# Placement of the softmax row-sum, normalisation and output-projection steps in the attention schedule, relative to the value products

A Trainium2 kernel in raw Bass, reviewed for correctness before it was run.

## The reference

~~~python
import numpy as np
import jax
import jax.numpy as jnp
def _softmax(x, axis=-1):
    return jax.nn.softmax(x, axis=axis)
def _gelu(x):
    return jax.nn.gelu(x, approximate=True)
def _silu(x):
    return jax.nn.silu(x)
def _sigmoid(x):
    return jax.nn.sigmoid(x)
def _layernorm(x, axis=-1, eps=1e-05):
    m = jnp.mean(x, axis=axis, keepdims=True)
    v = jnp.var(x, axis=axis, keepdims=True)
    return (x - m) / jnp.sqrt(v + eps)
def _scatter_add(tgt, idx, src, axis=0):
    return tgt.at[idx].add(src)
def _segment_sum(src, seg, n):
    return jax.ops.segment_sum(src, seg, n)
kernel_name = 'mk_adaln_d1_jaxref_r8_b6ec93'
def setup_inputs(seed: int=0):
    np.random.seed(seed)
    _w = jnp.asarray
    def _L0_attn_setup():
        import jax, jax.numpy as jnp
        import numpy as np
        EMB = 128
        NQ = 16
        NKV = 4
        D = 64
        B, S = (1, 256)
        ROPE_BASE = 10000.0
        def _rotary(t):
            d = t.shape[-1]
            inv_freq = 1.0 / ROPE_BASE ** (jnp.arange(0, d, 2, dtype=jnp.float32) / d)
            pos = jnp.arange(t.shape[1], dtype=jnp.float32)
            ang = pos[:, None] * inv_freq[None, :]
            cos = jnp.concatenate([jnp.cos(ang), jnp.cos(ang)], axis=-1)[None, :, None, :]
            sin = jnp.concatenate([jnp.sin(ang), jnp.sin(ang)], axis=-1)[None, :, None, :]
            x1, x2 = (t[..., :d // 2], t[..., d // 2:])
            t_rot = jnp.concatenate([-x2, x1], axis=-1)
            return t * cos + t_rot * sin
        key = jax.random.key(seed)
        ks = jax.random.split(key, 5)
        std = 0.02
        return {'x': jax.random.normal(ks[0], (B, S, EMB), jnp.float32), 'Wq': jax.random.normal(ks[1], (EMB, NQ * D), jnp.float32) * std, 'bq': jnp.zeros((NQ * D,), jnp.float32), 'Wk': jax.random.normal(ks[2], (EMB, NKV * D), jnp.float32) * std, 'bk': jnp.zeros((NKV * D,), jnp.float32), 'Wv': jax.random.normal(ks[3], (EMB, NKV * D), jnp.float32) * std, 'bv': jnp.zeros((NKV * D,), jnp.float32), 'Wo': jax.random.normal(ks[4], (NQ * D, EMB), jnp.float32) * std, 'bo': jnp.zeros((EMB,), jnp.float32)}
    _L0_attn_in = _L0_attn_setup()
    def _L0_ffn_setup():
        import jax, jax.numpy as jnp
        import numpy as np
        W_SCALE = 0.02
        TOP_K = 2
        key = jax.random.key(seed)
        ks = jax.random.split(key, 5)
        B, S, H, I, E = (2, 128, 128, 512, 8)
        return {'x': jax.random.normal(ks[0], (B, S, H), dtype=jnp.float32), 'gate': jax.random.normal(ks[1], (H, E), dtype=jnp.float32) * W_SCALE, 'experts_w1': jax.random.normal(ks[2], (E, H, I), dtype=jnp.float32) * W_SCALE, 'experts_w2': jax.random.normal(ks[3], (E, I, H), dtype=jnp.float32) * W_SCALE, 'experts_w3': jax.random.normal(ks[4], (E, H, I), dtype=jnp.float32) * W_SCALE}
    _L0_ffn_in = _L0_ffn_setup()
    _L0_c = _w((lambda *s: np.random.randn(*s).astype(np.float32) * 0.05)(1, 128))
    _L0_wmod = _w((lambda *s: np.random.randn(*s).astype(np.float32) * 0.05)(128, 6 * 128) * 128 ** (-0.5))
    _d = {'L0_attn_x': _L0_attn_in['x'], 'L0_attn_Wq': _L0_attn_in['Wq'], 'L0_attn_bq': _L0_attn_in['bq'], 'L0_attn_Wk': _L0_attn_in['Wk'], 'L0_attn_bk': _L0_attn_in['bk'], 'L0_attn_Wv': _L0_attn_in['Wv'], 'L0_attn_bv': _L0_attn_in['bv'], 'L0_attn_Wo': _L0_attn_in['Wo'], 'L0_attn_bo': _L0_attn_in['bo'], 'L0_ffn_gate': _L0_ffn_in['gate'], 'L0_ffn_experts_w1': _L0_ffn_in['experts_w1'], 'L0_ffn_experts_w2': _L0_ffn_in['experts_w2'], 'L0_ffn_experts_w3': _L0_ffn_in['experts_w3'], 'L0_c': _L0_c, 'L0_wmod': _L0_wmod}
    _x0 = _d['L0_attn_x']
    _d['L0_attn_x'] = jax.random.normal(jax.random.fold_in(jax.random.key(seed), 1), (1, 2048, 128), dtype=_x0.dtype)
    del _x0
    return _d
def reference(L0_attn_x, L0_attn_Wq, L0_attn_bq, L0_attn_Wk, L0_attn_bk, L0_attn_Wv, L0_attn_bv, L0_attn_Wo, L0_attn_bo, L0_ffn_gate, L0_ffn_experts_w1, L0_ffn_experts_w2, L0_ffn_experts_w3, L0_c, L0_wmod):
    def _L0_attn_ref(x, Wq, bq, Wk, bk, Wv, bv, Wo, bo):
        import jax, jax.numpy as jnp
        import numpy as np
        EMB = 128
        NQ = 16
        NKV = 4
        D = 64
        B, S = (1, 256)
        ROPE_BASE = 10000.0
        def _rotary(t):
            d = t.shape[-1]
            inv_freq = 1.0 / ROPE_BASE ** (jnp.arange(0, d, 2, dtype=jnp.float32) / d)
            pos = jnp.arange(t.shape[1], dtype=jnp.float32)
            ang = pos[:, None] * inv_freq[None, :]
            cos = jnp.concatenate([jnp.cos(ang), jnp.cos(ang)], axis=-1)[None, :, None, :]
            sin = jnp.concatenate([jnp.sin(ang), jnp.sin(ang)], axis=-1)[None, :, None, :]
            x1, x2 = (t[..., :d // 2], t[..., d // 2:])
            t_rot = jnp.concatenate([-x2, x1], axis=-1)
            return t * cos + t_rot * sin
        b, s, _ = x.shape
        g = NQ // NKV
        q = (x @ Wq + bq).reshape(b, s, NQ, D)
        k = (x @ Wk + bk).reshape(b, s, NKV, D)
        v = (x @ Wv + bv).reshape(b, s, NKV, D)
        q = _rotary(q)
        k = _rotary(k)
        qg = q.reshape(b, s, NKV, g, D)
        scale = 1.0 / jnp.sqrt(jnp.float32(D))
        logits = jnp.einsum('bqhgd,bkhd->bhgqk', qg, k) * scale
        causal = jnp.tril(jnp.ones((s, s), bool))
        logits = jnp.where(causal, logits, jnp.float32(-1e+30))
        w = jax.nn.softmax(logits, axis=-1)
        out = jnp.einsum('bhgqk,bkhd->bqhgd', w, v).reshape(b, s, NQ * D)
        return out @ Wo + bo
    def _L0_ffn_ref(x, gate, experts_w1, experts_w2, experts_w3):
        import jax, jax.numpy as jnp
        import numpy as np
        W_SCALE = 0.02
        TOP_K = 2
        E = experts_w1.shape[0]
        router_logits = jnp.einsum('bsh,he->bse', x, gate)
        routing_weights, selected = jax.lax.top_k(router_logits, TOP_K)
        routing_weights = jax.nn.softmax(routing_weights, axis=-1)
        onehot = jax.nn.one_hot(selected, E, dtype=x.dtype)
        tok_w = jnp.einsum('bsk,bske->bse', routing_weights, onehot)
        g = jnp.einsum('bsh,ehi->ebsi', x, experts_w1)
        u = jnp.einsum('bsh,ehi->ebsi', x, experts_w3)
        hid = jax.nn.silu(g) * u
        eo = jnp.einsum('ebsi,eih->ebsh', hid, experts_w2)
        out = jnp.einsum('ebsh,bse->bsh', eo, tok_w)
        return out
    x = L0_attn_x
    mod = (_silu(L0_c) @ L0_wmod).reshape(L0_c.shape[0], 6, 1, -1)
    sa, ca, ga, sb, cb, gb = (mod[:, 0], mod[:, 1], mod[:, 2], mod[:, 3], mod[:, 4], mod[:, 5])
    ga = (2 * (ga >= 0) - 1) * jnp.maximum(jnp.abs(ga), 0.25)
    gb = (2 * (gb >= 0) - 1) * jnp.maximum(jnp.abs(gb), 0.25)
    h = _layernorm(x, axis=-1) * (1 + ca) + sa
    x = x + ga * _L0_attn_ref(h, L0_attn_Wq, L0_attn_bq, L0_attn_Wk, L0_attn_bk, L0_attn_Wv, L0_attn_bv, L0_attn_Wo, L0_attn_bo)
    h = _layernorm(x, axis=-1) * (1 + cb) + sb
    x = x + gb * _L0_ffn_ref(h, L0_ffn_gate, L0_ffn_experts_w1, L0_ffn_experts_w2, L0_ffn_experts_w3)
    return x
_drawn_inputs = setup_inputs
def setup_inputs(seed=0):
    import zlib
    import numpy as np
    out = dict(_drawn_inputs(seed))
    spreads = {'L0_attn_bq': (0.0, 0.8),
     'L0_attn_bk': (0.0, 0.8),
     'L0_attn_bv': (0.0, 0.536),
     'L0_attn_bo': (0.0, 0.323)}
    factors = {'L0_attn_Wq': 8.0,
     'L0_attn_Wk': 8.0,
     'L0_attn_Wv': 8.0,
     'L0_attn_Wo': 3.813,
     'L0_ffn_gate': 8.0,
     'L0_ffn_experts_w1': 8.0,
     'L0_ffn_experts_w2': 8.0,
     'L0_ffn_experts_w3': 8.0}
    for name, (base, spread) in spreads.items():
        noise = np.random.default_rng([zlib.crc32(name.encode()), seed]).standard_normal(out[name].shape)
        drawn = base * np.exp(spread * noise) if base else spread * noise
        out[name] = jnp.asarray(drawn.astype(out[name].dtype))
    for name, factor in factors.items():
        out[name] = (out[name] * factor).astype(out[name].dtype)
    return out
~~~

## The kernel before

This version passed the check below.

Parts that the change does not touch are left out, as marked.

~~~python
from contextlib import ExitStack
import numpy as np
import concourse.bass as bass
from concourse import mybir
ALU = mybir.AluOpType
ACT = mybir.ActivationFunctionType
AX = mybir.AxisListType
F32 = mybir.dt.float32
F32R = mybir.dt.float32r
BF16 = mybir.dt.bfloat16
P = 128
BANK = 512
HEAD = 64
HALF = HEAD // 2
LN_EPS = 1e-5
GATE_FLOOR = 0.25
MASKED = -1e30
FAR = 3e38
ROPE_BASE = 10000.0
def rotary_tables(tokens):
    inv_freq = (1.0 / np.float32(ROPE_BASE) ** (np.arange(0, HEAD, 2, dtype=np.float32) / np.float32(HEAD)))
    angle = np.arange(tokens, dtype=np.float32)[:, None] * inv_freq.astype(np.float32)[None, :]
    cos, sin = np.cos(angle).astype(np.float32), np.sin(angle).astype(np.float32)
    return cos, np.concatenate([-sin, sin], 1)
def by_partition(table):
    return np.ascontiguousarray(table.reshape(-1, P, table.shape[1]).transpose(1, 0, 2).reshape(P, -1))
def constants(tokens):
    cos, sin = rotary_tables(tokens)
    row, col = np.arange(P)[:, None], np.arange(P)[None, :]
    return {
        "k_cos": by_partition(cos),
        "k_sin": by_partition(sin),
        "k_ident": np.eye(P, dtype=np.float32),
        "k_causal": np.stack([np.where(col <= row, 0.0, MASKED), np.where(row <= col, 0.0, MASKED)], 1)
        .astype(np.float32),
    }
def block_kernel(nc, x_in, Wq, bq, Wk, bk, Wv, bv, Wo, bo, gate, w1, w2, w3, c, wmod,
                 cos, sin, ident_in, causal_in, out):
    T, E = x_in.shape[1], x_in.shape[2]
    GROUPS = Wk.shape[1] // HEAD
    QH = Wq.shape[1] // HEAD // GROUPS
    PAIRS = QH // 2
    TILES = T // P
    QK = (QH + 1) * HEAD
    QKV = QK + HEAD
    NX, INNER = w1.shape[0], w1.shape[2]
    IT = INNER // P
    SLOT_TILES = 2 * TILES + NX - 1
    SLOT_QUADS, Y_ROWS = 4, 16
    ROW = E + 4
    W_FIRST, W_STEP, FIRST, TOKEN = range(E, ROW)
    Y_SPACE = 3 * T + SLOT_TILES * P
    TB = BANK // P
    SCORE_BANKS, RING_BANKS, KEY_SLOTS = 2, 4, 5
    CHUNKS = TILES // TB
    LEAD = 2 * TB
    EARLY, EARLY_LOWS, LOW_ROWS = TILES - TB, 6, 9
    EARLY_SLOTS = (2 * EARLY * P - NX * (P - 1) + P - 1) // P // TB * TB
    SCALE = float(HEAD) ** -0.5
    assert E == P and SCALE == 0.125 and QH == 4
    PAIR_STEPS = range(CHUNKS * PAIRS)
    N_J = CHUNKS * PAIRS
    LAST = GROUPS * N_J - 1
    def together(J, q, r):
        return q == J % N_J // PAIRS and 2 * (TB - r) <= TB
    def score_step(J, q, r, m):
        return "s", J, q, r, 0 if together(J, q, r) else m
    def weight(x):
        if x[0] in ("s", "max"):
            _, J, m, t, b = x if x[0] == "max" else (x[0], x[1], x[4], x[3], x[2])
            part = 1.0 if b < J % N_J // PAIRS else ((t + 1) if x[0] == "max" else (TB - t)) / TB
            if x[0] == "s" and together(J, b, t):
                part *= 2
            return part * (3.78 if x[0] == "max" else 2.0)
        if x[0] == "gap":
            return x[1]
        return {"pv": 2.1, "qmax": 1.5, "proj": 3.0, "low": 3.0, "qk": 3.5, "poolsum": 0.01, "maxed": 0.25,
                "diagsum": 3.3, "quadsum": 0.01, "sum": 2.8, "rowsum": 12.6, "norm": 2.8, "modulation": 0.01, "norm_x": 0.01, "turn_x": 2.0,
                "out": 8.0, "ln_stats": 1.0, "ln_scale": 1.0, "ln_turn": 2.0, "ln_dev": 0.01, "router": 4.0, "route_exp": 0.01, "count": 4.0, "rowpart": 0.01, "send": 1.0,
                "weights": 1.0}[x[0]]
    def maxima(J, m):
        return [("max", J, m, t, b) for t in range(TB) for b in range(J % N_J // PAIRS + 1)] + [("maxed", J, m)]
    def max_steps(J):
        first, second = maxima(J, 0), maxima(J, 1)
        return first + second[:3] + [("qmax", J, 0)] + second[3:]
    def parts(ch):
        i = ch * TB
        return [("proj", i), ("proj", i + 1), ("low", i), ("proj", i + 2), ("low", i + 1), ("proj", i + 3),
                ("low", i + 2), ("low", i + 3)]
    def turned(ch):
        return [("qk", ch * TB + t) for t in range(TB)]
    def tail_steps(J):
        steps = [("sum", J, m, piece) for m in range(2) for piece in range(3)]
        steps += [("rowsum", J), ("norm", J)]
        return steps + ([("out", J // PAIRS)] if J % PAIRS == PAIRS - 1 else [])
    def diag_steps(J):
        if J // PAIRS == CHUNKS - 1:
            return [("diagsum", J, m, part) for m in range(2) for part in range(2)]
        return [("poolsum", J, m, J // PAIRS) for m in range(2)]
    main = []
    starts, pending = [], []
    for J in PAIR_STEPS:
        starts.append(len(main))
        for q in range(J // PAIRS + 1):
            for r in range(TB):
                main += [("s", J, q, r, 0)] + [("s", J, q, r, 1)] * (not together(J, q, r))
                if q < J // PAIRS and r % 2 == 0:
                    main.append(("gap", 2.1 * len(pending)))
                else:
                    main += pending
                    pending = []
                if r == (1 if q < J // PAIRS else 0) and q > 1:
                    if q < CHUNKS - 1:
                        main += [("poolsum", J, m, q - 1) for m in range(2)]
                    else:
                        main += [("quadsum", J, m, q - 1, part) for m in range(2) for part in range(TB)]
                pending.append(("pv", J, q, r))
    starts.append(len(main))
    before = np.cumsum([0.0] + [weight(x) for x in main])
    begin = [float(before[k]) for k in starts]
    begin += [begin[-1] + x for x in begin[1:3]]
    paired = [k for k in range(1, len(main)) if main[k][0] == main[k - 1][0] == "pv"]
    for k in paired:
        before[k] = before[k - 1]
    def place(items, lo, hi):
        at = [begin[int(x)] + (x % 1) * (begin[int(x) + 1] - begin[int(x)]) for x in (lo, hi)]
        ends = np.cumsum([weight(x) for x in items])
        return [(at[0] + (at[1] - at[0]) * float(end - weight(x) / 2) / float(ends[-1]), x)
                for x, end in zip(items, ends)]
    def merge(*placed):
        return [x for _, x in sorted((y for items in placed for y in items), key=lambda y: y[0])]
    end = N_J
    side = [
        place(turned(2), 2.59, 3.05), place(parts(3), 3.23, 4.08),
        place(turned(3), 3.84, 4.87),
        place(max_steps(3), 2.01, 2.95), place(max_steps(4), 2.82, 3.88), place(max_steps(5), 4.02, 4.88),
        place(max_steps(6), 4.89, 5.72), place(max_steps(7), 5.77, 6.8),
        place(diag_steps(6) + tail_steps(6), 7.0, 7.48),
    ] + [place([("qmax", J, 1)], J - 0.03, J - 0.02) for J in range(2, N_J)]\
      + [place(diag_steps(J), J + 1.02, J + 1.1) for J in range(5)]\
      + [place(tail_steps(J), J + 1.36, J + 2.02) for J in range(5)]
    second_chunk = [
        place(maxima(2, 0), 0.5, 1.25), place([("qmax", 2, 0)] + maxima(2, 1), 1.27, 1.8), place(parts(2), 0.6, 2.59),
    ]
    lead = [[("proj", k)] * (k < 2 * TB) + [("low", k - 1)] * (0 < k <= 2 * TB) + [("qk", k - 2)] * (k > 1)
            for k in range(2 * TB + 2)]
    opening = [
        place([x for xs in lead[TB + 2:] for x in xs], 0.0, 1.0),
        place(max_steps(1), 0.1, 0.8), place([("qmax", 1, 1)], 0.9, 0.91),
        place([("modulation", 1)], 0.3, 0.31), place([("norm_x", 0)], 0.55, 0.56),
        place([("turn_x", 2)], 0.7, 0.71), place([("turn_x", 3)], 0.85, 0.86),
        place([("modulation", 2)], 0.97, 0.98), place([("modulation", 3)], 2.9, 2.91),
        place(maxima(2, 0), 1.05, 1.5), place([("qmax", 2, 0)] + maxima(2, 1), 1.52, 1.9), place(parts(2), 1.05, 2.59),
    ]
    next_group = [
        place(diag_steps(5), 6.05, 6.1), place(tail_steps(5), 6.22, 6.84),
        place(parts(CHUNKS), 5.1, 6.0), place(turned(CHUNKS), 6.1, 6.3), place(parts(CHUNKS + 1), 7.0, 7.8),
        place(maxima(end, 0) + maxima(end, 1), 6.85, 7.4), place(maxima(end + 1, 0) + maxima(end + 1, 1), 7.4, 7.9),
        place([("qmax", end, m) for m in range(2)], 7.9, 7.97),
        place([("qmax", end + 1, m) for m in range(2)], 8.02, 8.3),
        place(turned(CHUNKS + 1), 8.05, 8.5),
        place(diag_steps(7), 8.03, 8.4), place(tail_steps(7), 8.45, 9.3),
    ]
    last_pair = [
        place(diag_steps(5), 6.03, 6.06), place(tail_steps(5), 6.08, 6.36),
        place([("ln_stats", 0)], 6.4, 6.41), place([("ln_dev", 0)], 6.5, 6.51), place([("ln_scale", 0)], 6.52, 6.53),
        place([("ln_turn", r) for r in range(CHUNKS - 1)], 6.62, 6.68),
        place([("router", 0)], 6.72, 6.73), place([("route_exp", 0)], 6.8, 6.81), place([("count", 0)], 6.82, 6.83),
        place([("send", t) for t in range(EARLY)], 6.85, 7.6),
        place([("weights", e) for e in range(EARLY_LOWS)], 7.5, 7.88),
        [(begin[end] + 5e-4, ("weights", e)) for e in range(EARLY_LOWS, NX)],
        [(begin[end] + 1e-3, x) for x in (("rowsum", end - 1), ("norm", end - 1))],
    ]
    ROWPARTS = {("pv", end - 1, 3, 1): (0, 1), ("pv", end - 1, 3, 2): (2, 3, TB, TB + 1, TB + 2), ("pv", end - 1, 3, 3): (TB + 3,)}
    def sums_of_last(order):
        kept = []
        for p, x in order:
            if x[0] in ("poolsum", "quadsum") and x[1] == end - 1:
                continue
            kept.append((p, x))
            if x[0] == "pv" and x[1] == end - 1 and x[2] in (1, 2):
                kept += [(p, ("quadsum", end - 1, m, x[2], x[3])) for m in range(2)]
            kept += [(p, ("rowpart", end - 1, k)) for k in ROWPARTS.get(x, ())]
        return kept
    def group_order(*more):
        return [y for items in ([(float(b), x) for b, x in zip(before, main) if x[0] != "gap"], [(begin[end], x) for x in pending],
                                *side, *more) for y in items]
    def of_group(order, g):
        per_group = {"proj": TILES, "low": TILES, "qk": TILES, "out": CHUNKS}
        alone = ("modulation", "norm_x", "turn_x", "ln_stats", "ln_scale", "ln_dev", "ln_turn", "router", "route_exp", "count", "send",
                 "weights")
        return [x if x[0] in alone else (x[0], x[1] + g * per_group.get(x[0], N_J)) + x[2:] for x in order]
    lead_in = []
    for k in range(TB + 2):
        lead_in += lead[k]
        if k == 1:
            lead_in.append(("modulation", 0))
        if k > 1:
            lead_in += [("max", 0, m, k - 2, 0) for m in range(2)]
    lead_in += [(kind, 0, m) for kind in ("maxed", "qmax") for m in range(2)]
    steps = of_group(lead_in, 0)
    placed = []
    for g in range(GROUPS):
        begun = second_chunk if g else opening
        order = group_order(*begun, *next_group) if g < GROUPS - 1 else sums_of_last(group_order(*begun, *last_pair))
        at = [(p + g * begin[end], x) for (p, _), x in zip(order, of_group([x for _, x in order], g))]
        placed.append(at)
    steps += merge(*placed)
    SCORES, RING, AV = 0, 2, 6
    class Counts:
        def __init__(self, order):
            self.order = order
            self.at = {}
            number = {}
            for x in order:
                self.at[x] = number.setdefault(x[0], 0)
                number[x[0]] += 1
            self.number = number
            self.slot_at, self.engine_of = {}, []
            for x in order:
                for key, engine in {
                    "proj": [(x, "dve")], "qk": [(("q",) + x[1:], "act"), (("k",) + x[1:], "act")],
                    "max": [(x, "dve")], "qmax": [(x, "act")], "rowsum": [(x, "dve")] if x[1] < LAST else [], "rowpart": [(("rowsum", x[1]), "dve")] if x[0] == "rowpart" and x[2] == 0 else [],
                    "out": [(x, "dve")], "turn_x": [(x, "act")], "ln_turn": [(x, "act")], "router": [(x, "dve")], "count": [(x, "dve")],
                }.get(x[0], []):
                    self.slot_at[key] = len(self.engine_of)
                    self.engine_of.append(engine)
            self.vector_links = sum((x[0] == "maxed" and x[1] % N_J >= PAIRS)
                                    + (x[0] == "sum" and x[1] % N_J not in range(PAIRS) and x[3] == 1)
                                    + 2 * (x[0] == "rowsum")
                                    for x in order)
            held = [self.slot_at["rowsum", J] for J in (LAST - 1, LAST)]
            assert held == [len(self.engine_of) - 2, len(self.engine_of) - 1]
            self.lent = [held[0] - SCORE_BANKS + b for b in range(SCORE_BANKS)]
            self.last_scores = self.at["s", LAST, 0, 0, 0]
            assert RING_BANKS == 2 * SCORE_BANKS and self.last_scores % SCORE_BANKS == 0
        def score_bank(self, x):
            k = self.at[x]
            if k < self.last_scores + SCORE_BANKS or (k - self.last_scores) % RING_BANKS < SCORE_BANKS:
                return SCORES + k % SCORE_BANKS
            return RING + self.lent[k % SCORE_BANKS] % RING_BANKS
        def scores_before(self, x):
            k = self.at[x]
            if k < self.last_scores + SCORE_BANKS:
                return k - SCORE_BANKS
            return k - RING_BANKS if k >= self.last_scores + RING_BANKS else None
        def emptied(self, key):
            n = self.slot_at[key]
            return self.engine_of[n], self.engine_of[:n + 1].count(self.engine_of[n])
    def local(J):
        return J % N_J // PAIRS
    QUADS = 7
    quad_of, quad_owner = {}, []
    for x in steps:
        if x[0] == "s" and x[3] == 0:
            _, J, q, _, m = x
            if q < local(J) or q == 0:
                quad_of[J, m, q] = len(quad_owner)
                quad_owner.append((J, m, q))
    def acc_quad(J, m):
        return quad_of[J, m, max(local(J) - 1, 0)] % QUADS
    with ExitStack() as ctx:
        def sb(name, shape, dt=F32):
            return ctx.enter_context(nc.sbuf_tensor(name, shape, dt))
        def sem(name):
            return ctx.enter_context(nc.semaphore(name))
        PS = ctx.enter_context(nc.psum_tensor("PS", [P, 8, BANK], F32))
        ident = sb("ident", [P, P])
        ident16 = sb("ident16", [P, P], BF16)
        causal16 = sb("causal16", [P, 2, P], BF16)
        lower = sb("lower", [P, TILES * (P + HALF + HEAD) + 2 * GROUPS * QKV + 6 * QK])
        lower_at = [0]
        def in_lower(*shape):
            at = lower_at[0]
            lower_at[0] += int(np.prod(shape))
            view = lower[:, at:lower_at[0]]
            return view if len(shape) == 1 else view.rearrange("p (a b) -> p a b", a=shape[0])
        hT = in_lower(TILES, P)
        wqkv, bqkv = in_lower(GROUPS, QKV), in_lower(GROUPS, QKV)
        cos_sb, sin_sb = in_lower(TILES, HALF), in_lower(TILES, HEAD)
        qkv_sb, rotated = in_lower(2, QK), in_lower(2, QK)
        rot_cos, rot_sin = in_lower(QK), in_lower(QK)
        raw = lower[:, 0:NX * 2 * INNER].rearrange("p (x a n) -> p x a n", x=NX, a=2)
        returned = lower[:, 0:2 * TILES * E].rearrange("p (c t e) -> p c t e", c=2, e=E)
        wo_sb = sb("wo_sb", [P, GROUPS, PAIRS, E])
        c_sb = sb("c_sb", [P, 1])
        ones = sb("ones", [P, HEAD])
        gate_sb = sb("gate_sb", [P, NX])
        modcol = sb("modcol", [P, 4])
        gates = sb("gates", [P, 2, E])
        XA = sb("XA", [P, TILES, E])
        stats = sb("stats", [P, TILES, 6])
        moments = sb("moments", [P, TILES, 2])
        rstd = sb("rstd", [P, TILES])
        HALF_W, SLOT_W = PAIRS * BANK, 2 * BANK
        QMAX_W, SPLIT_W = 2 * TB * QH * P, TB * (2 * QK + 1 + P)
        store = sb("store", [P, SPLIT_W + QMAX_W + 6 * HALF_W + KEY_SLOTS * SLOT_W], F32R)
        area, area_at = {}, {}
        at = 0
        for name, words in (("split", SPLIT_W), ("q_max", QMAX_W), ("QT_even", 2 * HALF_W), ("QT_odd", HALF_W),
                            ("QMT", HALF_W), ("KT_free", SLOT_W), ("QT_odd_last", HALF_W), ("QMT_last", HALF_W),
                            ("KT", (KEY_SLOTS - 1) * SLOT_W)):
            area[name], area_at[name] = store[:, at:at + words], at
            at += words
        assert area_at["QT_odd_last"] - area_at["QT_odd"] == 3 * HALF_W and HALF_W == SLOT_W
        two_pairs = {0: area["QT_even"],
                     1: store[:, area_at["QT_odd"]:area_at["QT_odd"] + 6 * HALF_W]}
        def QT_rows(c):
            return two_pairs[c].rearrange("p (j m n) -> p j m n", j=PAIRS, n=BANK)[:, :, 0:2]
        def QT(c, h, lo, hi):
            return QT_rows(c)[:, h // 2, h % 2, lo:hi]
        def QMT(h):
            return area[("QMT", "QMT_last")[h // 2]][:, h % 2 * BANK:(h % 2 + 1) * BANK]
        def QMT_rows(j):
            return area[("QMT", "QMT_last")[j]].rearrange("p (m n) -> p m n", m=2)
        FREE_SLOT = GROUPS * CHUNKS % KEY_SLOTS
        def KT(tile, tiles=1):
            slot = tile // TB % KEY_SLOTS
            others = [s for s in range(KEY_SLOTS) if s != FREE_SLOT]
            of_slot = area["KT_free"] if slot == FREE_SLOT else \
                area["KT"][:, others.index(slot) * SLOT_W:(others.index(slot) + 1) * SLOT_W]
            return of_slot.rearrange("p (a n) -> p a n", a=2)[:, :, tile % TB * P:(tile % TB + tiles) * P]
        q_max = area["q_max"].rearrange("p (c t h n) -> p c t h n", c=2, t=TB, h=QH)
        split = area["split"].rearrange("p (t n) -> p t n", t=TB)
        def halves_of(b):
            return split[:, b, 0:2 * QK].rearrange("p (h a n) -> p h a n", a=2, n=HEAD)
        V = sb("V", [P, TILES + 2 * TB, HEAD])
        def values(i):
            g, t = divmod(i, TILES)
            return t + TILES if t < 2 * TB and g % 2 else t
        part_max = sb("part_max", [P, TB, CHUNKS])
        sum_cols = sb("sum_cols", [P, BANK])
        inv_cols = sb("inv_cols", [P, BANK // 32])
        inv_rows = sum_cols
        later_keys = sb("later_keys", [P, BANK])
        attnT = sb("attnT", [P, PAIRS, BANK])
        full = sb("full", [P, QUADS, TB, BANK])
        diag = sb("diag", [P, 2, TB, BANK])
        X = full[:, 0].rearrange("p a b -> p (a b)").rearrange("p (i e) -> p i e", e=E)
        flat = full[:, :].rearrange("p q a b -> p (q a b)")
        normed = flat[:, 3 * TB * BANK:4 * TB * BANK].rearrange("p (i e) -> p i e", e=E)
        wmod_sb = full[:, 1].rearrange("p a b -> p (a b)")[:, 0:6 * E]
        causal = full[:, 2, 0, 0:2 * P].rearrange("p (a b) -> p a b", b=P)
        silu_c, bo_sb, gate_bo = (full[:, 2, 1, n * P:(n + 1) * P] for n in range(3))
        gate_abs, gate_sign = (full[:, 2, 2, n * 2 * E:(n + 1) * 2 * E].rearrange("p (a b) -> p a b", b=E)
                               for n in range(2))
        BLANK_QUAD = 4
        blank = flat[:, BLANK_QUAD * TB * BANK:BLANK_QUAD * TB * BANK + SLOT_TILES * ROW].rearrange("p (k e) -> p k e", e=ROW)
        EXPERT_W = 4 * INNER
        h_parts = store[:, NX * EXPERT_W:NX * EXPERT_W + 4 * BANK].rearrange("p (b a n) -> p b a n", b=2, a=2)
        assert EARLY_LOWS * EXPERT_W <= area_at["QT_odd_last"]
        parts_of = store[:, 0:NX * EXPERT_W].rearrange("p (x w a n) -> p x w a n", x=NX, w=2, a=2)
        free_at, free_to = [0], 5 * TB * BANK
        def in_full(words):
            at = free_at[0]
            free_at[0] += words
            assert free_at[0] <= free_to
            return flat[:, at:at + words]
        slots = in_full(SLOT_QUADS * TB * ROW).rearrange("p (k e) -> p k e", e=ROW)
        hT_full = in_full(2 * BANK).rearrange("p (b n) -> p b n", b=2)
        silu_g = in_full(2 * INNER).rearrange("p (b n) -> p b n", b=2)
        hidden = in_full(2 * INNER).rearrange("p (b n) -> p b n", b=2)
        hidden_T = in_full(2 * INNER).rearrange("p (b t n) -> p b t n", b=2, t=IT)
        rows_late = in_full(TB * ROW).rearrange("p (i e) -> p i e", e=ROW)
        hT_late = sum_cols[:].rearrange("p (i e) -> p i e", e=P)
        w2_sb = diag[:].rearrange("p m r n -> p (m r n)").rearrange("p (x t e) -> p x t e", x=NX, t=IT)
        rows_early_at = lower.shape[-1] - LOW_ROWS * ROW
        hT_early_at = rows_early_at - EARLY * P
        beats_at = hT_early_at - EARLY * NX * NX
        rows_low = lower[:, rows_early_at:rows_early_at + LOW_ROWS * ROW].rearrange("p (i e) -> p i e", e=ROW)
        hT_early = lower[:, hT_early_at:rows_early_at].rearrange("p (i e) -> p i e", e=P)
        FIRST_RAW = beats_at // (2 * INNER)
        NEXT_RAW = rows_early_at // (2 * INNER)
        y_rows = lower[:, 2 * TILES * E:2 * TILES * E + Y_ROWS * E].rearrange("p (k e) -> p k e", e=E)
        def carver(view):
            at = [0]
            def carve(*shape):
                words = int(np.prod(shape))
                part = view[:, at[0]:at[0] + words]
                at[0] += words
                assert at[0] <= view.shape[-1]
                names = "abc"[:len(shape)]
                if len(shape) == 1:
                    return part
                return part.rearrange("p (%s) -> p %s" % (" ".join(names), " ".join(names)),
                                      **{k: v for k, v in zip(names[1:], shape[1:])})
            return carve
        small = carver(wo_sb[:, 0:GROUPS - 1].rearrange("p g j e -> p (g j e)"))
        logits, rank, tok_w = small(EARLY, NX), small(EARLY, NX), small(EARLY, NX)
        best, tok_sum = small(EARLY), small(EARLY)
        place_of, second = small(2, EARLY), small(EARLY)
        rows_high = small(EARLY - LOW_ROWS, ROW)
        def tables_of(view):
            small = carver(view)
            over, owner, below = small(NX, 2 * EARLY), small(SLOT_TILES, NX), small(NX, NX)
            picked = owner.rearrange("p k x -> p (k x)")[:, 0:2 * EARLY * NX].rearrange("p (c t x) -> p c t x", c=2, x=NX)
            return (view.rearrange("p (t a b) -> p t a b", a=NX, b=NX), over, owner, below,
                    small(EARLY, NX), small(EARLY, NX), picked)
        TABLES = [tables_of(lower[:, beats_at:hT_early_at]), tables_of(in_full(EARLY * NX * NX))]
        small = carver(V[:, 0:2 * TB].rearrange("p i d -> p (i d)"))
        ones16, earlier16 = small(P // 2).bitcast(BF16), small(P // 2).bitcast(BF16)
        numbers, owner_of, weight_of, other, upto = (small(SLOT_TILES), small(SLOT_TILES), small(SLOT_TILES),
                                                     small(SLOT_TILES), small(NX, NX))
# ... lines 404 to 409 left out
        sent = nc.dram_tensor("sent", [SLOT_TILES * P, ROW], F32)
        made = nc.dram_tensor("made", [Y_SPACE, E], F32)
# ... lines 412 to 449 left out
        POOL_OPS = 4
        PROJECTIONS = ((Wq, bq, slice(0, QH * HEAD)), (Wk, bk, slice(QH * HEAD, QK)), (Wv, bv, slice(QK, QKV)))
        ring_sem = {"act": ring_act, "dve": ring_dve}
        n = Counts(steps)
        TURN_BANK, LATE_BANK = AV, AV + 1
        assert LAST % 2 == 1
        BATCH = [(range(EARLY), ((range(LOW_ROWS), rows_low), (range(LOW_ROWS, EARLY), rows_high))),
                 (range(EARLY, TILES), ((range(EARLY, TILES), rows_late),))]
        def row_of(t):
            return [rows[:, t - tiles[0], :] for _, parts in BATCH for tiles, rows in parts if t in tiles][0]
        def quad_turn(k):
            if k == EARLY_SLOTS - 2:
                return EARLY_SLOTS // TB
            q = k // TB + 1
            return q if k % TB == 1 and q < QUADS_OF_SLOTS and q != EARLY_SLOTS // TB else None
        def y_bank(k):
            return LATE_BANK if k > LATE_SEND and k % 2 else 5
        LATE_OUT, LATE_TURN, LATE_ROUTER, LATE_COUNT, LATE_SEND = -1, 1, 2, 5, 7
        QUADS_OF_SLOTS = -(-SLOT_TILES // TB)
# ... lines 469 to 471 left out
        def _(sp):
# ... lines 473 to 507 left out
            def fetch(k):
                tiles = quad_tiles(k)
                at = k % SLOT_QUADS * TB
                sp.dma_start(slots[:, at:at + len(tiles), :],
                             sent.ap()[tiles[0] * P:(tiles[-1] + 1) * P].rearrange("(k p) e -> p k e", p=P))\
                  .then_inc(fetched[k % SLOT_QUADS], 16)
            sp.wait_ge(ring_filled, n.slot_at["rowsum", LAST - 1] + 1)
            sp.wait_ge(quad_added, n.at["quadsum", LAST, 1, 1, TB - 1] + 1)
            sp.wait_ge(scattered, 2 * (EARLY - LOW_ROWS) * 16)
            fetch(0)
            sp.wait_ge(pv_done, n.number["pv"])
            sp.wait_ge(ring_filled, n.slot_at["rowsum", LAST] + 1)
            sp.wait_ge(diag_added, n.number["diagsum"] // 2)
            sp.dma_start(w2_sb, w2.rearrange("x (t p) e -> p x t e", p=P)).then_inc(ld_w2, 16)
# ... lines 522 to 541 left out
        def _(pool):
# ... lines 543 to 559 left out
            def walk():
                for x in n.order:
# ... lines 562 to 565 left out
                    elif x[0] == "poolsum":
# ... lines 567 to 570 left out
                        if q < ch:
                            a, b = quad_of[J, m, q] % QUADS, quad_of[J, m, q - 1] % QUADS
                            for r in range(TB):
                                pool.wait_ge(pv_done, n.at["pv", J, q, r] + 1)
                                last = nc.gpsimd.tensor_tensor(full[:, a, r], full[:, a, r], full[:, b, r], ALU.add)
                            last.then_inc(pool_added, 1)
# ... lines 577 to 579 left out
                        if ch:
                            pool.wait_ge(pv_done, n.at["pv", J, ch - 1, TB - 1] + 1)
                            for r in range(TB):
                                last = nc.gpsimd.tensor_tensor(acc[:, r, r * P:BANK], acc[:, r, r * P:BANK],
# ... lines 584 to 643 left out
        def _(act):
# ... lines 645 to 680 left out
            def weights_rounded(e):
                act.wait_ge(ld_w13[e], 32)
                if e == 0:
                    act.wait_ge(ring_filled, n.slot_at["qmax", LAST, 1] + 1)
                if (e + 1) * EXPERT_W > area_at["QT_odd"]:
                    J = LAST if e >= EARLY_LOWS else LAST - 1
# ... lines 687 to 697 left out
            def exps(x):
# ... lines 699 to 701 left out
                if q < ch:
                    k = quad_of[J, m, q]
                    if r == 0 and k >= QUADS:
                        oJ, om, oq = quad_owner[k - QUADS]
                        if oq >= local(oJ) - 1:
                            act.wait_ge(ring_filled, n.slot_at["rowsum", oJ] + 1)
                        else:
                            if ("poolsum", oJ, om, oq + 1) in n.at:
                                act.wait_ge(pool_added, n.at["poolsum", oJ, om, oq + 1] + 1)
                            else:
                                act.wait_ge(quad_added, n.at["quadsum", oJ, om, oq + 1, TB - 1] + 1)
                    if r == 0 and k == BLANK_QUAD:
                        act.wait_ge(cleared, 16)
                    act.wait_ge(scores_ready, n.at[x] + 1)
                    nc.scalar.activation(full[:, k % QUADS, r, :], PS[:, bank, :], ACT.Exp).then_inc(probs_ready, 1)
                else:
                    if r == 0 and J > 0:
                        act.wait_ge(pv_done, n.at["pv", J - 1, local(J - 1), TB - 1] + 1)
                        if ("poolsum", J - 1, m, local(J - 1)) in n.at:
                            act.wait_ge(pool_added, n.at["poolsum", J - 1, m, local(J - 1)] + 1)
# ... lines 722 to 803 left out
        def _(dve):
# ... lines 805 to 883 left out
            def step(x):
# ... lines 885 to 892 left out
                elif kind == "ln_stats":
                    dve.wait_ge(ring_dve, n.emptied(("out", GROUPS * CHUNKS - 2))[1])
                    tile_stats(XA, range(EARLY))
                    variance(range(EARLY))
                    dve.wait_ge(pv_done, n.at["pv", LAST - N_J, CHUNKS - 1, TB - 1] + 1)
                    dve.wait_ge(ring_filled, n.slot_at["k", GROUPS * TILES - 1] + 1)
                    tables()
# ... lines 900 to 947 left out
                elif kind == "quadsum":
                    _, J, m, q, k = x
                    dve.wait_ge(pv_done, n.at["pv", J, q, k] + 1)
                    if q > 1:
                        if ("poolsum", J, m, q - 1) in n.at:
# ... lines 953 to 988 left out
                elif kind == "rowsum":
                    J = x[1]
# ... lines 991 to 996 left out
                elif kind == "norm":
                    J = x[1]
                    dve.wait_ge(pv_done, n.at["pv", J, local(J), TB - 1] + 1)
                    nc.vector.tensor_tensor(attnT[:, J % PAIRS, :], PS[:, AV + J % 2, :], inv_rows[:], ALU.mult)\
                      .then_inc(attn_ready, 1)
# ... lines 1002 to 1210 left out
        def _(pe):
# ... lines 1212 to 1231 left out
            def need(s, value):
                if known.get(id(s), 0) < value:
                    known[id(s)] = value
                    pe.wait_ge(s, value)
            def step(x):
# ... lines 1237 to 1295 left out
                elif kind == "s":
# ... lines 1297 to 1326 left out
                    last.then_inc(scores_ready, 1)
                elif kind == "pv":
                    _, J, q, r = x
                    ch = local(J)
                    need(probs_ready, n.at[score_step(J, q, r, 1)] + 1)
                    if q == 0 and r == 0 and J >= 2:
                        need(attn_ready, n.at["norm", J - 2] + 1)
                    kt = q * TB + r
                    q0 = r * P if q == ch else 0
# ... lines 1336 to 1341 left out
                elif kind == "rowpart":
                    J, k = x[1:]
                    bank = ring_bank(("rowsum", J)) if k == 0 else RING + n.slot_at["rowsum", J] % RING_BANKS
                    if k < TB:
                        need(quad_added, max(n.at["quadsum", J, m, CHUNKS - 2, k] for m in range(2)) + 1)
# ... lines 1347 to 1351 left out
                    if k == 2 * TB - 1:
                        last.then_inc(ring_filled, 1)
                elif kind == "rowsum" and x[1] == LAST:
                    pass
                elif kind == "rowsum":
                    J = x[1]
# ... lines 1358 to 1381 left out
                elif kind == "out":
                    ch = x[1]
                    need(attn_ready, n.at["norm", PAIRS * ch + PAIRS - 1] + 1)
                    bank = ring_bank(x)
                    for t in range(TB):
# ... lines 1387 to 1408 left out
            def gate_up(k):
# ... lines 1410 to 1416 left out
                for a, w, part in ((0, 0, 0), (0, 0, 1), (0, 1, 0), (0, 1, 1), (1, 0, 0), (1, 1, 0)):
                    last = nc.tensor.matmul(PS[:, bank + w, :], h_parts[:, q % 2, a, j * P:(j + 1) * P],
                                            parts_of[:, bass.ds(e, 1), w, part, :].rearrange("p o n -> p (o n)"),
                                            start=(a == 0 and part == 0), stop=(a == 1))
                last.then_inc(gu_filled, 1)
                return e
# ... lines 1423 to 1443 left out
            def late(k):
                bank = PS[:, LATE_BANK]
                if k == LATE_OUT:
                    pe.wait_ge(attn_ready, n.at["norm", LAST] + 1)
                    for t in range(TB):
                        for j in range(PAIRS):
# ... lines 1450 to 1466 left out
            for x in n.order:
                if x == ("norm", LAST):
                    pe.wait_ge(attn_ready, n.at["norm", LAST - 1] + 1)
                    turn_rows(0)
                step(x)
# ... lines 1472 to 1491 left out
_INS = ["L0_attn_x", "L0_attn_Wq", "L0_attn_bq", "L0_attn_Wk", "L0_attn_bk", "L0_attn_Wv", "L0_attn_bv",
        "L0_attn_Wo", "L0_attn_bo", "L0_ffn_gate", "L0_ffn_experts_w1", "L0_ffn_experts_w2",
        "L0_ffn_experts_w3", "L0_c", "L0_wmod"]
_OUTS = [((1, 2048, 128), "float32")]
def kernel(**inputs):
# ... lines 1497 to 1504 left out
    for name, a in laid.items():
        arrays[f"in_{name}_dram"] = a
        args.append(nc.dram_tensor(f"in_{name}_dram", a.shape, _mybir.dt.from_np(a.dtype), kind="ExternalInput").ap())
    for i, (shape, dtype) in enumerate(_OUTS):
        dt = _mybir.dt.from_np(_np.dtype(dtype))
        args.append(nc.dram_tensor(f"out_{i}_dram", shape, dt, kind="ExternalOutput").ap())
# ... lines 1511 to 1514 left out
~~~

## The change

The schedule is one merged list of steps that PE, ACT, DVE and Pool walk, and the ring slots and most semaphore counts of these steps are derived from it. The change moves each `rowsum` except the last to just behind the next `pv` position, so the tensor engine issues the row sums behind a value product and not between two score products. The `norm` of the same pair, and the `out` of the same chunk, move later by the same distance, which keeps their spacing. Arithmetic, buffers and wait rules are unchanged.

~~~diff
--- before.py
+++ after.py
@@ -204,9 +204,19 @@
         begun = second_chunk if g else opening
         order = group_order(*begun, *next_group) if g < GROUPS - 1 else sums_of_last(group_order(*begun, *last_pair))
         at = [(p + g * begin[end], x) for (p, _), x in zip(order, of_group([x for _, x in order], g))]
         placed.append(at)
-    steps += merge(*placed)
+    def sums_behind_values(placed):
+        ends = sorted({p for items in placed for p, x in items if x[0] == "pv"})
+        shift = {}
+        for items in placed:
+            for p, x in items:
+                if x[0] == "rowsum" and x[1] < LAST:
+                    shift[x[1]] = next(e for e in ends if e >= p) + 1e-6 - p
+        return [[(p + shift.get(x[1], 0.0) if x[0] in ("rowsum", "norm") else
+                  p + shift.get(x[1] * PAIRS + PAIRS - 1, 0.0) if x[0] == "out" else p, x) for p, x in items]
+                for items in placed]
+    steps += merge(*sums_behind_values(placed))
     SCORES, RING, AV = 0, 2, 6
     class Counts:
         def __init__(self, order):
             self.order = order
~~~

## The check

The check is the build for the chip, then a run in the instruction-level simulator with its race detector on. The run must end, and the outputs must be finite and agree with the reference within bounds. The ways it can end:

A. it passes
B. a data race: two accesses to the same memory (SBUF, PSUM or DRAM) that nothing orders, a PSUM bank conflict among them
C. a semaphore race: a wait that different increments can meet, or an increment or clear that is not ordered with a wait and can change what the wait sees
D. deadlock or hang: instructions wait on each other for ever, whether the build finds the cycle, the simulator stops, or the run times out
E. NaN or inf turns up in an output or on the way
F. wrong values: finite, but they differ from the reference by more than the check allows
G. a read of memory that was never written or still holds another tile's data, or an access out of bounds
H. the build refuses the kernel: no space, an operand or instruction that the hardware rules do not allow, or a check of the builder such as low-precision accumulation
I. the chip stops the program with an error

## The review, before the run

Only the order changes. `Counts` recomputes slots and wait values from the new list, so the risk is a wait whose producer now stands later in some engine's program.

**Positions.** With the given weights a full quad costs 28.6 and a diagonal one about 18.4. `begin` is 0, 16.3, 34.7, 81.7, 128.7, 204.32, 279.94, 384.24, 488.54. A pair step of local chunk 3 is L = 104.3 long. Its `pv` pairs lie at offsets 10.1, 24.4, 38.7, 53.0, 67.3, 81.62, followed by four single ones.

**AV bank reuse, `need(attn_ready, n.at["norm", J - 2] + 1)`.** Moved norms of J=0..5 land at about 35.6, 78.3, 131.1, 199.5, 282.7, 359.6. The first `pv` of J+2 stands at 44.8, 91.8, 138.8, 214.4, 290.0, 394.3. All norms stay ahead.

**Quad reuse, the least trusted place.** `exps` reuses `full` modulo `QUADS` = 7. When the old owner was an accumulator, it runs `act.wait_ge(ring_filled, n.slot_at["rowsum", oJ] + 1)`.
- Numbering quads in order, J=5 owns 12..15 and J=6 owns 16..21.
- Quad 21 is (J=6, m=1, q=2). It takes over quad 14, which is (J=5, m=0, q=1).
- `local(5) - 1` is 1, so the ACT wait is on rowsum 5.
- `("s", 6, 2, 0, 1)` stands at offset 59.2 in J=6.
- Rowsum 5 comes from `place(tail_steps(5), 6.22, 6.84)`. Its centre is 0.22L + 0.5746·0.62L = 60.1. Before the change it was therefore issued just after that score and before the next `pv` pair.
- The next `pv` at or after 60.1 is at 67.3. That is the pair `pv(6,1,3)`, `pv(6,2,0)`, which share a position through the `paired` loop. Rowsum 5 moves to 67.3 + 1e-6, behind both.

Now `pv(6,2,0)` executes `need(probs_ready, n.at[score_step(J, q, r, 1)] + 1)`, so PE waits for the exp of `("s", 6, 2, 0, 1)`. ACT holds that exp until `ring_filled` counts rowsum 5. PE issues rowsum 5 only after `pv(6,2,0)`. PE and ACT wait on each other, already in group 0. Earlier accumulator reuses (quads 7–14, 17 and 18 against rowsums 0–4) have their rowsum well ahead.

**A second cycle, in the last group.** There `tail_steps(5)` lies in 6.08..6.36, so rowsum 29 has offset 25.1. It just misses the `pv` at 24.4 and goes to 38.7, a shift of 13.6. `("out", 14)` moves from 34.6 to 48.2. `ln_stats` is not moved and stands at 42.2. It starts with `dve.wait_ge(ring_dve, n.emptied(("out", GROUPS * CHUNKS - 2))[1])`, which counts DVE's own emptying of out 14. That step is now later in DVE's program, so DVE would wait for itself.

**Checked and found safe.**
- Builder assertion on `held`: rowsum 30 moves from offset 40.0 to 53.0 in J=31. It is still behind every other ring slot and ahead of the first `rowpart` at 99.1, so the assertion holds.
- `next(e for e in ends if e >= p)` always finds a value, because every rowsum below `LAST` has a later `pv`.
- Index of the `out` shift: `x[1] * PAIRS + PAIRS - 1` is the global J of the chunk's second pair, which is right in all groups.
- `sum_cols`, `inv_cols` and `attnT`: the sums of J+1 still start after the norm of J, and `out` stays ahead of the next write of `attnT`.
- Shapes, dtypes, access patterns and numerics are untouched, and no new read of unwritten memory appears before the stall.

The closed cycle comes before any output is written, so wrong values have no chance to show.

A 2%, B 2%, C 1%, D 92%, E 0.5%, F 1%, G 0.5%, H 1%, I 0%

Forecast: D

## The result

The version deadlocked.

~~~text
DeadlockException: Deadlock detected!
simulate(): machine quiescent with 33 timeline(s) still parked — deadlock:
  core 0 I-2118: parked on SemWait { wait: SyncWait { sync_type: semaphore, id: 125, ant_name: Some("ring_filled"), wait_mode: sem_ge_imm, wait_value: Some(240), wait_reg: None }, receive_overhead_ns: 4 }
  core 0 I-469: parked on SemWait { wait: SyncWait { sync_type: semaphore, id: 132, ant_name: Some("pv_done"), wait_mode: sem_ge_imm, wait_value: Some(56), wait_reg: None }, receive_overhead_ns: 35 }
  core 0 I-471: parked on DeviceAcquire { device: Engine { engine: Pool, component: WAIT_STAGE }, role: OTHER, parts: DeviceParts { mask: 65535, mode: 0 } }
  core 0 I-4737: parked on SemWait { wait: SyncWait { sync_type: semaphore, id: 125, ant_name: Some("ring_filled"), wait_mode: sem_ge_imm, wait_value: Some(240), wait_reg: None }, receive_overhead_ns: 7 }
  core 0 I-4739: parked on DeviceAcquire { device: Engine { engine: DVE, component: WAIT_STAGE }, role: OTHER, parts: DeviceParts { mask: 65535, mode: 0 } }
  core 0 I-473: parked on DeviceAcquire { device: Engine { engine: Pool, component: WAIT_STAGE }, role: OTHER, parts: DeviceParts { mask: 65535, mode: 0 } }
  core 0 I-4741: parked on DeviceAcquire { device: Engine { engine: DVE, component: WAIT_STAGE }, role: OTHER, parts: DeviceParts { mask: 65535, mode: 0 } }
  core 0 I-4743: parked on DeviceAcquire { device: Engine { engine: DVE, component: WAIT_STAGE }, role: OTHER, parts: DeviceParts { mask: 65535, mode: 0 } }
  core 0 I-475: parked on DeviceAcquire { device: Engine { engine: Pool, component: WAIT_STAGE }, role: OTHER, parts: DeviceParts { mask: 65535, mode: 0 } }
  core 0 I-477: parked on DeviceAcquire { device: Engine { engine: Pool, component: WAIT_STAGE }, role: OTHER, parts: DeviceParts { mask: 65535, mode: 0 } }
  core 0 I-480: parked on DeviceAcquire { device: Engine { engine: Pool, component: WAIT_STAGE }, role: OTHER, parts: DeviceParts { mask: 65535, mode: 0 } }
  core 0 I-71: parked on SemWait { wait: SyncWait { sync_type: semaphore, id: 139, ant_name: Some("low_ready"), wait_mode: sem_ge_imm, wait_value: Some(64), wait_reg: None }, receive_overhead_ns: 0 }
  core 0 I-8654: parked on DeviceAcquire { device: Engine { engine: PE, component: WAIT_STAGE }, role: OTHER, parts: DeviceParts { mask: 65535, mode: 0 } }
  core 0 I-8654: parked on SemWait { wait: SyncWait { sync_type: semaphore, id: 131, ant_name: Some("probs_ready"), wait_mode: sem_ge_imm, wait_value: Some(102), wait_reg: None }, receive_overhead_ns: 29 }
[cut]
~~~

## The repair

A later version passed the same check. Against the failing version:

~~~diff
--- before.py
+++ after.py
@@ -199,29 +199,50 @@
             lead_in += [("max", 0, m, k - 2, 0) for m in range(2)]
     lead_in += [(kind, 0, m) for kind in ("maxed", "qmax") for m in range(2)]
     steps = of_group(lead_in, 0)
     placed = []
     for g in range(GROUPS):
         begun = second_chunk if g else opening
         order = group_order(*begun, *next_group) if g < GROUPS - 1 else sums_of_last(group_order(*begun, *last_pair))
         at = [(p + g * begin[end], x) for (p, _), x in zip(order, of_group([x for _, x in order], g))]
         placed.append(at)
+    def local(J):
+        return J % N_J // PAIRS
+    QUADS = 7
+    def quads_in(order):
+        owners = []
+        for x in order:
+            if x[0] == "s" and x[3] == 0:
+                _, J, q, _, m = x
+                if q < local(J) or q == 0:
+                    owners += [(J, k, q) for k in range(2)] if together(J, q, 0) else [(J, m, q)]
+        return owners
     def sums_behind_values(placed):
-        ends = sorted({p for items in placed for p, x in items if x[0] == "pv"})
+        at = {x: p for items in placed for p, x in items}
+        ends = sorted({p for x, p in at.items() if x[0] == "pv"})
+        owners = quads_in([x for x in merge(*placed)])
+        wanted = {}
+        for old, (J, m, q) in zip(owners, owners[QUADS:]):
+            if old[2] >= local(old[0]) - 1 and q < local(J):
+                p = at["s", J, q, 0, m]
+                wanted[old[0]] = min(p, wanted.get(old[0], p))
         shift = {}
-        for items in placed:
-            for p, x in items:
-                if x[0] == "rowsum" and x[1] < LAST:
-                    shift[x[1]] = next(e for e in ends if e >= p) + 1e-6 - p
+        for x, p in at.items():
+            if x[0] == "rowsum" and x[1] < LAST:
+                behind = min(e for e in ends if e >= p)
+                if x[1] < 24 and behind < wanted.get(x[1], behind + 1):
+                    shift[x[1]] = behind + 1e-6 - p
         return [[(p + shift.get(x[1], 0.0) if x[0] in ("rowsum", "norm") else
                   p + shift.get(x[1] * PAIRS + PAIRS - 1, 0.0) if x[0] == "out" else p, x) for p, x in items]
                 for items in placed]
     steps += merge(*sums_behind_values(placed))
+    quad_owner = quads_in(steps)
+    quad_of = {key: k for k, key in enumerate(quad_owner)}
     SCORES, RING, AV = 0, 2, 6
     class Counts:
         def __init__(self, order):
             self.order = order
             self.at = {}
             number = {}
             for x in order:
                 self.at[x] = number.setdefault(x[0], 0)
                 number[x[0]] += 1
@@ -251,28 +272,18 @@
             return RING + self.lent[k % SCORE_BANKS] % RING_BANKS
         def scores_before(self, x):
             k = self.at[x]
             if k < self.last_scores + SCORE_BANKS:
                 return k - SCORE_BANKS
             return k - RING_BANKS if k >= self.last_scores + RING_BANKS else None
         def emptied(self, key):
             n = self.slot_at[key]
             return self.engine_of[n], self.engine_of[:n + 1].count(self.engine_of[n])
-    def local(J):
-        return J % N_J // PAIRS
-    QUADS = 7
-    quad_of, quad_owner = {}, []
-    for x in steps:
-        if x[0] == "s" and x[3] == 0:
-            _, J, q, _, m = x
-            if q < local(J) or q == 0:
-                quad_of[J, m, q] = len(quad_owner)
-                quad_owner.append((J, m, q))
     def acc_quad(J, m):
         return quad_of[J, m, max(local(J) - 1, 0)] % QUADS
     with ExitStack() as ctx:
         def sb(name, shape, dt=F32):
             return ctx.enter_context(nc.sbuf_tensor(name, shape, dt))
         def sem(name):
             return ctx.enter_context(nc.semaphore(name))
         PS = ctx.enter_context(nc.psum_tensor("PS", [P, 8, BANK], F32))
         ident = sb("ident", [P, P])
~~~

## Which parts matter

Each of these was run through the same check:

- only the part of the repair at lines 208 to 214 (from `def sums_behind_values(placed):`) of the failing version: passed the check

## Why

The change moves every `rowsum` before the last to `next(e for e in ends if e >= p) + 1e-6`. It asks only where the next `pv` stands, and not who waits for the row sum before that `pv`.

**The move that closes the cycle.** Rowsum 5 stood at offset 60.1 of J=6, between `("s", 6, 2, 0, 1)` at 59.2 and `("s", 6, 2, 1, 0)` at 63.3. The next `pv` position is 67.3, shared by `pv(6,1,3)` and `pv(6,2,0)`, and rowsum 5 now stands behind both. PE's order becomes:
- `s(6,2,0,1)`, `s(6,2,1,0)` and `s(6,2,1,1)`, which are score numbers 101, 102 and 103. J=0..5 give 6+6+14+14+22+22 = 84 scores, and two full quads of J=6 give 16 more before number 100.
- `pv(6,1,3)` and `pv(6,2,0)`, numbers 55 and 56.
- rowsum 5.

**The holder on ACT.** Quad 21, (6, m=1, q=2), reuses quad 14, (5, m=0, q=1), because `QUADS = 7`. Here `oq >= local(oJ) - 1` holds, so ACT executes `act.wait_ge(ring_filled, n.slot_at["rowsum", oJ] + 1)` for rowsum 5 before the exp of score 101. Counting ring slots in the new order puts rowsum 5 at slot 239, so the wait value is 240, the value in the message.

**The waiter on PE.** PE is parked on `probs_ready` 102, the exp of score 101. Pool is parked on `pv_done` 56, which is `pv(6,1,3)`. So PE stands in front of that product. The step there that fits is `s(6,2,1,1)`: `scores_before` gives 103 − `SCORE_BANKS` = 101, so its bank is free at 102. The line that waits is left out.

So PE cannot pass score 103 until ACT does exp 101, ACT waits for rowsum 5, and rowsum 5 stands later in PE's program. DVE waits for the same 240, and Pool waits for a `pv` behind PE's stall. Both are held up by the cycle and are not part of it. The `low_ready` 64 wait is not traced here.

**The repair.** The partial run decides: the part around `sums_behind_values` alone passes. It must carry `local`, `QUADS` and `quads_in`, since `wanted` needs them.
- `wanted` records, for each old accumulator owner, the first score step whose quad reuse waits for its rowsum. The test `behind < wanted.get(...)` refuses a shift past it. For J=5 the limit is 59.2 and the target is 67.3, so rowsum 5 stays at its old place. The same holds for J=13 and J=21. This removes the cycle in the order itself and silences nothing.
- `x[1] < 24` leaves the last group's rowsums unmoved. By the code this matters separately. Rowsum 29 would go from 25.1 to 38.7, below its limit of 59.2, and carry `out` 14 from 34.6 to 48.2, behind `ln_stats` at 42.2, which waits for that `out` to be emptied. The failing run stopped long before.

Computing `quad_owner` and `quad_of` earlier and deleting the later block is rearrangement. The `together(J, q, 0)` branch in `quads_in` is never taken, because 2·4 ≤ 4 is false.

Not settled: whether `wanted` without the bound of 24 passes. No run separates the two.

## On a chip

The kernel would hang on a chip too: PE, whose matmuls keep program order, and ACT each wait on a semaphore that only a later instruction of the other can raise. This rests on the kernel's own waits and on the Trainium skill's page "Debugging Trainium Hangs", which lists an unsatisfiable set of semaphore waits as a cause of hangs; no chip run is shown.

## The review in hindsight

The review was right, and the step that decided it was working out quad reuse with numbers: "Quad 21 is (J=6, m=1, q=2). It takes over quad 14", followed by setting rowsum 5's new place, behind 67.3, against `pv(6,2,0)`, which needs the exp of the score at 59.2. The old offset 60.1 was behind that score too, so the score's offset alone does not decide. The message's `ring_filled` 240 and `probs_ready` 102 are the waits for that row sum and for that exp.

One detail is off. The review says "Now `pv(6,2,0)` executes `need(probs_ready, ...)`, so PE waits". PE had not got that far, since Pool still lacked `pv_done` 56, which is `pv(6,1,3)`. With `SCORE_BANKS` 2, `scores_before` asks for the same exp already at `s(6,2,1,1)`, score number 103, ahead of both products. The cycle and its cause are the same.

Its second cycle, `ln_stats` against `out` 14, was not reached by the run. The repair's `x[1] < 24` leaves that order alone, but no run tests it separately.

## What to carry to other kernels

When a step is moved later in a generated schedule, list every wait on its result and check that the producer still stands ahead of anything its own engine needs from those waiters. Semaphore values recomputed from the new order stay consistent with it and still do not exclude a cycle. Buffers reused modulo a small number make such waits easy to overlook: work out which old owner each reuse takes over, and check the move against the first reuse that waits for that owner.
